# A change to a kernel

A Trainium2 kernel in raw Bass. Each change is traced through the code before it is run; then its result is given, and at the end why.

## The inputs

From the reference program:

~~~python
kernel_name = 'mk_decoder_postln_d2_seqx_r8_f0a696'
~~~

The reference program's inputs, by name, type and shape:

~~~text
x: float32 [2, 256, 256]
ctx_2048: float32 [2, 512, 256]
mask_BxS2_bk0: bool [2, 512]
L0_attn_W_qkv: float32 [768, 256]
L0_attn_W_out: float32 [256, 256]
L0_ffn_gate_w: float32 [8, 256]
L0_ffn_W: float32 [256, 256]
L0_ffn_atoms: float32 [64, 2048]
L0_ffn_expert_atom_weights: float32 [8, 64]
L0_ffn_importance: float32 [8, 2048]
L0_ffn_mask_idx: int32 [2048]
L1_attn_Wq: float32 [256, 256]
L1_attn_Wk: float32 [256, 256]
L1_attn_Wv: float32 [256, 256]
L1_attn_Wo: float32 [256, 256]
L1_xattn_Wq: float32 [256, 256]
L1_xattn_bq: float32 [256]
L1_xattn_Wkv: float32 [256, 512]
L1_xattn_bkv: float32 [512]
L1_xattn_Wp: float32 [256, 256]
L1_xattn_bp: float32 [256]
L1_ffn_w_gate: float32 [256, 64]
L1_ffn_w_shared_up: float32 [256, 128]
L1_ffn_w_shared_down: float32 [64, 256]
L1_ffn_w_up: float32 [64, 256, 64]
L1_ffn_w_down: float32 [64, 32, 256]
~~~

## The kernel

This version passes the check below. Parts that the changes do not touch are left out, as marked.

~~~python
import itertools
import math
from contextlib import ExitStack
import numpy as np
import concourse.bass as bass
from concourse import mybir
from concourse.alu_op_type import AluOpType as ALU
ACT = mybir.ActivationFunctionType
AX = mybir.AxisListType
F32 = mybir.dt.float32
BF16 = mybir.dt.bfloat16
F16 = mybir.dt.float16
I32 = mybir.dt.int32
I16 = mybir.dt.int16
U32 = mybir.dt.uint32
U16 = mybir.dt.uint16
U8 = mybir.dt.uint8
P = 128
B, S, D = 2, 256, 256
N = B * S
TT = N // P
DC = D // P
M = 512
MT = M // P
KT = B * MT
EPS_LN = 1e-5
EPS_LIN = 1e-9
E0, NA, NS = 8, 64, 2048
SJ = NS // P
H1, DH1 = 32, 8
HU = 4
UC = P // (HU * DH1)
HX, DHX = 16, 16
PAIR = 2 * DHX
KW = 64
E1, HE, HS, TOPK, CAP = 64, 32, 64, 6, 128
EG = P // HE
NG = E1 // EG
MASKED = -1.0e30
LOWEST = -3.0e38
ROUND = 12582912.0
STAGES = 6
HEADS = (0, 3, 4, 7, 2, 1, 6, 5, 8, 11, 12, 15, 10, 9, 14, 13)
TINY16 = 2.0 ** -24
UP_PARTS = 8
AHEAD = 6
PX = 4
PT = 6
SHARE = ((2, 6), 9)
GROUP = 4
EARLY = 2
TRASH = D * D
NORM_AT = 14
def build(nc, t, out):
    with ExitStack() as ctx:
        def sb(name, shape, dt=F32):
            return ctx.enter_context(nc.sbuf_tensor(name, shape, dt))
        sems = {}
        def sem(name):
            if name not in sems:
                sems[name] = ctx.enter_context(nc.semaphore(name))
            return sems[name]
        ps = ctx.enter_context(nc.psum_tensor("ps", [P, 8 * 512], F32))
        def bank(k, n=1):
            return ps[:, 512 * k:512 * (k + n)]
# ... lines 66 to 75 left out
        ctxT = sb("ctxT", [P, DC, B * M])
        ctx_tok = sb("ctx_tok", [P, KT, D])
        mask_u8 = sb("mask_u8", [P, B, M], U8)
        mask_add = sb("mask_add", [P, B, M])
# ... lines 80 to 99 left out
        ones_b = sb("ones_b", [P, P], BF16)
        keep_state = sb("keep_state", [P, N])
        iota_row = sb("iota_row", [P, D])
        part_id = sb("part_id", [P, DC])
        window = sb("window", [P, 2, 4 * P], BF16)
        zero = sb("zero", [P, 1])
        settled = sb("settled", [P, 1])
        head_of = sb("head_of", [P, UC, HU])
        head_sel = sb("head_sel", [P, HU])
        head_rows = sb("head_rows", [H1, D])
        small = sb("small", [P, 2048])
        area = {"a": sb("area_a", [P, 12288]), "b": sb("area_b", [P, 14336])}
        taken = {"small": 0}
        area["small"] = small
        def carve(where, at, shape, dt=F32, rows=P):
            words = math.prod(shape) * mybir.dt.size(dt) // 4
            assert at + words <= area[where].shape[1], (where, at, shape)
            v = area[where][0:rows, at:at + words]
            if dt != F32:
                v = v.bitcast(dt)
            if len(shape) == 2:
                v = v.rearrange("p (a b) -> p a b", a=shape[0])
            if len(shape) == 3:
                v = v.rearrange("p (a b c) -> p a b c", a=shape[0], b=shape[1])
            return v
        def tiny(shape, dt=F32):
            v = carve("small", taken["small"], shape, dt)
            taken["small"] += (math.prod(shape) * mybir.dt.size(dt) + 3) // 4
            return v
        exp_kq = [carve("a", 0, [2, N]), carve("b", 16 * N, [2, N])]
        relu_kq = [carve("a", 2 * N, [2, N]), carve("b", 18 * N, [2, N])]
        phi_k = carve("a", 4 * N, [N])
        kv = carve("a", 5 * N, [N])
        kv_sum = carve("a", 6 * N, [N])
        k_sum = carve("a", 7 * N, [N])
        phi_q = carve("a", 8 * N, [N])
        den = carve("a", 9 * N, [N])
        num = carve("a", 10 * N, [N])
        lin = carve("a", 11 * N, [DC, N])
        s2 = carve("a", 8 * N, [TT, M])
        p2 = carve("a", 0, [TT, M])
        pT2 = carve("a", 4 * M, [TT, MT, P])
        mx2, nb2, z2, rz2 = tiny([TT]), tiny([TT]), tiny([TT]), tiny([TT])
        atoms = carve("b", 0, [NS], rows=NA)
        idx_row = carve("b", NS, [NS], I32)
        same = carve("b", 2 * NS, [SJ, GROUP * P], BF16)
        same_tri = carve("b", 20 * N, [SJ, P], BF16)
        apart = carve("b", 22 * N, [2, GROUP * P])
        imp = carve("b", 24 * N, [SJ * E0])
        w_rest = carve("b", 24 * N + SJ * E0, [SJ, E0])
        w_parts = carve("b", 24 * N + 2 * SJ * E0, [SJ, 3 * E0], BF16)
        clean = carve("b", 25 * N, [(TRASH + NS) * E0 // (4 * P)])
        deltas = nc.dram_tensor("deltas", (TRASH + NS, E0), F32).ap()
        raw = carve("b", 4 * NS, [DC, D * E0])
        delta = carve("b", 2 * NS, [DC, E0, D])
        idx_col = sb("idx_col", [P, SJ], I32)
        entry_w = sb("entry_w", [P, SJ, E0])
        idx_low, idx_high, place = tiny([SJ], I32), tiny([SJ], I32), tiny([SJ], U32)
        idx_f, idx_neg, at_trash, offset, later, last_one = (tiny([SJ]) for _ in range(6))
        mix = tiny([NA])[0:E0]
        mix_z = tiny([3])[0:E0]
        mixT = tiny([E0])[0:NA]
        logit0, top0 = tiny([TT, E0]), tiny([TT, 8])
        idx0, idx0f = tiny([TT, 8], U32), tiny([TT, 8])
        gap0, exp0, w20, w10 = tiny([TT]), tiny([TT]), tiny([TT]), tiny([TT])
        hot0, hot1, gate0 = tiny([TT, E0]), tiny([TT, E0]), tiny([TT, E0])
        qT1 = carve("b", 18 * N, [DC, N])
        kT1 = carve("a", 2 * N, [DC, HU, N])
        v1 = carve("a", 10 * N, [TT * H1 // HU * HU, HU * DH1])
        p1 = carve("a", 18 * N, [2, 8 * P])
        pT1 = carve("b", 20 * N, [4, 8 * P])
        attT1 = carve("b", 12 * N, [2, DC, P])
        rzT1 = carve("b", 13 * N, [P], rows=H1)
        nmx1, z1, rz1 = tiny([2, 2 * HU]), tiny([TT, H1]), tiny([TT, H1])
        vTx = carve("a", 13 * N, [DC, B * M])
        kx = carve("a", 17 * N, [KT, D])
        ks = carve("a", 6 * N, [2, D])
        kres = carve("a", 7 * N, [2, D])
        kstack = carve("a", 8 * N, [2, HX * KW], BF16)
        vr = carve("b", 22 * N, [B * M])
        ivT = carve("a", 22 * N, [DC, B * M], BF16)
        kTx = carve("b", 0, [HX // 2, B * M], BF16)
        px = carve("b", 8 * N, [PX, B * M], I16)
        ivh = carve("b", 14 * N, [KT * HX, PAIR], F16)
        qstack = carve("a", 0, [TT, HX * KW], BF16)
        qTx = carve("b", 18 * N, [HX // 2, 2, N], BF16)
        qx = carve("a", 10 * N, [TT, D])
        pair_rows = sb("pair_rows", [HX, D])
        rzTx = sb("rzTx", [HX, P])
        attTx = sb("attTx", [P, 2, DC, P])
        kam, ksc, krs = tiny([KT, HX]), tiny([KT, HX]), tiny([KT, HX])
        vam, vsc, vrs, vup = tiny([DC]), tiny([DC]), tiny([DC]), tiny([DC])
        qam, qsc, qrs = tiny([TT, HX]), tiny([TT, HX]), tiny([TT, HX])
        mxx, nbx = tiny([TT * HX]), tiny([TT * HX])
        zx, rzx = tiny([TT, HX]), tiny([TT, HX])
        sx = carve("a", DC * E1 * 2 * HE, [3, B * M])
        pTx = [carve(where, at + k * KT * P // 2, [KT * P], I16)
               for where, at in (("a", DC * E1 * 2 * HE + 3 * B * M), ("b", 26 * N), ("b", 12 * N)) for k in range(2)]
        w_up = carve("a", 0, [DC, 2, E1 * HE])
        w_down = carve("a", DC * E1 * 2 * HE, [NG, D])
        gate1T = carve("b", 0, [N], rows=E1)
        silu = carve("b", N, [2, N])
        gated = carve("b", 18 * N, [AHEAD, N])
        gate_rows = carve("b", 24 * N, [4, N])
        gates_out = nc.dram_tensor("gates_out", (E1, N), F32).ap()
        hidden = carve("b", 5 * N, [2, N])
        shared = carve("b", 7 * N, [N], rows=HS)
        score1 = carve("b", 8 * N, [TT, E1])
        hot = carve("b", 8 * N + TT * E1, [TOPK, E1])
        picked = carve("b", 8 * N + TT * E1 + TOPK * E1, [TT, E1])
        picked_b = carve("b", 8 * N + 2 * TT * E1 + TOPK * E1, [TT, E1], BF16)
        gate1 = carve("b", 8 * N + 3 * TT * E1 + TOPK * E1, [TT, E1])
        base = 8 * N + 4 * TT * E1 + TOPK * E1
        silu_shared = carve("b", base + N, [N], rows=HS)
        top1, idx1, idx1f = tiny([TT, 8]), tiny([TT, 8], U32), tiny([TT, 8])
        sum1, rsum1 = tiny([TT]), tiny([TT])
        def proj(i):
            return bank(6 + i // 2)[:, D * (i % 2):D * (i % 2) + D]
        def s2_bank(i):
            return bank(i if i < 3 else 5)
        def kx_bank(k):
            return bank(k % 2 + (1 if k >= EARLY else 0))[:, 0:D]
        def nth(n, i):
            return TT * (n - 1) + i + 1
        def by_scalar(u):
            return u % SHARE[1] in SHARE[0]
        def unit5(u):
            return u // HX, HEADS[u % HX]
        def before5(u, by_act):
            return sum(by_scalar(k) == by_act for k in range(u))
        def turned_by_dma(eng, u):
            n = before5(u, False)
            eng.wait_ge(sem(f"turned_{n % PX}"), 16 * (n // PX + 1))
        def px_free(eng, u):
            if by_scalar(u):
                eng.wait_ge(sem("pTx_ps"), before5(u + 1, True))
            else:
                turned_by_dma(eng, u)
        def pTx_free(eng, u):
            if u >= PT:
                eng.wait_ge(sem("ox_ps"), (u - PT) // 2 + 1)
        def pTx_ready(eng, u):
            if by_scalar(u):
                eng.wait_ge(sem("pTx_act"), before5(u + 1, True))
            else:
                turned_by_dma(eng, u)
        items1 = [(i, c, hh, gp) for i in range(TT) for c in range(DC) for hh in range(1 + i % 2) for gp in range(2)]
        first1 = [next(n for n, x in enumerate(items1) if x[0] == i) for i in range(TT)] + [len(items1)]
        def blocks1(n):
            i, c, hh, gp = items1[n]
            nk = 1 + i % 2
            return [(j, b) for j in range(hh * HU // nk, (hh + 1) * HU // nk) for b in range(nk)]
        def scores1(n):
            return bank(2 * (n % 2), 2)
        block = ctx.enter_context(nc.Block())
        def linker(eng, name):
            count = [0]
            def link(ins):
                count[0] += 1
                ins.then_inc(sem(name), 1)
                eng.wait_ge(sem(name), count[0])
            return link
        @block.sync
        def _(sp):
            def load(name, dst, src, of=None):
                sp.dma_start(dst, src).then_inc(sem("in_" + (of or name)), 16)
# ... lines 266 to 302 left out
            if STAGES >= 6:
# ... lines 304 to 307 left out
                for u in range(TT * HX):
                    if not by_scalar(u):
                        n = before5(u, False)
                        sp.wait_ge(sem("px_ready"), u + 1)
                        pTx_free(sp, u)
                        sp.dma_start_transpose(out=pTx[u % PT].rearrange("p (k q) -> p k q", k=KT),
                                               in_=px[:, u % PX, :]).then_inc(sem(f"turned_{n % PX}"), 16)
                    if u % 6 == 5 and loaded < UP_PARTS:
# ... lines 316 to 333 left out
        def _(pool):
            link = linker(pool, "pool_chain")
            def select(buf, pattern, base, mult, op, fill):
                return pool.affine_select(out=buf, in_=buf, compare_op=op, fill=fill, base=base,
                                          pattern=pattern, channel_multiplier=mult)
# ... lines 339 to 370 left out
            def linear_numerator(c):
                pool.wait_ge(sem("sums_ready"), c + 1)
                if c:
                    pool.wait_ge(sem("lin_ready"), c)
                pool.tensor_tensor(out=num, in0=phi_q, in1=kv_sum, op=ALU.mult).then_inc(sem("num_ready"), 1)
            def inverse_deviation(n, i):
                pool.wait_ge(sem("var_ready"), nth(n, i))
                link(pool.tensor_scalar(var_eps[:, i:i + 1], meanvar[:, i, 1:2], EPS_LN, None, ALU.add))
                pool.tensor_tensor(out=rstd[:, i:i + 1], in0=var_eps[:, i:i + 1], in1=minus_half[:, i:i + 1],
                                   op=ALU.pow).then_inc(sem("rstd_ready"), 1)
            def earlier_or_self(g):
                if g == 0:
                    pool.wait_ge(sem("same_dve"), GROUP)
                else:
                    pool.wait_ge(sem("same_act"), GROUP * g)
                own = slice(GROUP * g, GROUP * (g + 1))
                pool.affine_select(out=same_tri[:, own, :], in_=same[:, own, 0:P], compare_op=ALU.is_ge, fill=0.0, base=0,
                                   pattern=[[0, GROUP], [1, P]], channel_multiplier=-1).then_inc(sem("tri_ready"), 1)
            def scatter(j):
                if j % (SJ // 2) == 0:
                    pool.wait_ge(sem("place_ready"), j // (SJ // 2) + 1)
                if j == 0:
                    pool.wait_ge(sem("deltas_cleared"), 16)
                elif j % GROUP == 0:
                    pool.wait_ge(sem("scattered"), 16 * j)
                pool.indirect_dma_start(out=deltas, out_offset=bass.IndirectOffsetOnAxis(ap=place[:, j:j + 1], axis=0),
                                        in_=entry_w[:, j, :], in_offset=None, compute_op=ALU.add).then_inc(sem("scattered"), 16)
# ... lines 398 to 421 left out
            for n in range(1, STAGES + 1):
# ... lines 423 to 447 left out
                for i in range(TT - 1 if n == 5 else 0, TT):
# ... lines 449 to 451 left out
                    if n == 2 and i == 1:
                        scatter(3 * GROUP - 1)
                    if n == 3 and GROUP + 2 * i < KT:
                        stack_keys(GROUP + 2 * i)
                        stack_keys(GROUP + 2 * i + 1)
# ... lines 457 to 461 left out
        def _(act):
# ... lines 463 to 465 left out
            def same_entries(j):
                if j == GROUP:
                    act.wait_ge(sem("idx_f_ready"), 1)
                    act.wait_ge(sem("in_idx_row_1"), 16)
                wide = (GROUP - j % GROUP) * P
                link(act.activation(apart[:, j % 2, 0:wide], idx_row[:, j * P:j * P + wide], ACT.Square, bias=idx_neg[:, j:j + 1]))
                act.activation(same[:, j, 0:wide], apart[:, j % 2, 0:wide], ACT.Relu, scale=-1.0, bias=1.0,
                               accum_out=later[:, j:j + 1]).then_inc(sem("same_act"), 1)
            def take_keys(k):
                act.wait_ge(sem("kx_ps"), k + 1)
                act.activation(kx[:, k, :], kx_bank(k), ACT.Copy).then_inc(sem("kx_out"), 1)
# ... lines 477 to 493 left out
            for v in range(DC * B):
# ... lines 495 to 498 left out
                for j in itertools.islice(chunk, 2):
                    same_entries(j)
            for k in range(EARLY):
                take_keys(k)
            def to_xT(n):
                for i in range(TT):
                    act.wait_ge(sem("xT_ps"), nth(n, i))
                    slot = bank(4 + i % 2)[:, 0:D].rearrange("p (c t) -> p c t", c=DC)
                    act.activation(xT[n % 2][:, :, i * P:(i + 1) * P], slot, ACT.Copy).then_inc(sem("xT_ready"), 1)
            def stage2():
                for i in range(TT):
                    act.wait_ge(sem("nb2_ready"), i + 1)
                    act.activation(p2[:, i, :], s2[:, i, :], ACT.Exp, bias=nb2[:, i:i + 1], scale=1.0 / 16,
                                   accum_out=z2[:, i:i + 1]).then_inc(sem("p2_ready"), 1)
                    if i:
                        evac2(i - 1)
                evac2(TT - 1)
            def evac2(i):
                act.wait_ge(sem("pT2_ps"), i + 1)
                act.activation(pT2[:, i].rearrange("p k q -> p (k q)"), bank(4 + i % 2), ACT.Copy).then_inc(sem("pT2_ready"), 1)
            def take_kTx(k):
                act.wait_ge(sem("kTx_ps"), k + 1)
                act.activation(kTx[:, :, k * P:(k + 1) * P], bank(4 + k % 2).bitcast(BF16).rearrange("p (c t) -> p c t", c=HX // 2),
                               ACT.Copy).then_inc(sem("kTx_ready"), 1)
            def stage3():
                act.wait_ge(sem("gap0_ready"), 1)
                act.activation(exp0, gap0, ACT.Exp).then_inc(sem("exp0_ready"), 1)
                for k in range(EARLY, KT):
                    take_keys(k)
                for pair in range(E0 // 2):
                    for c in range(DC):
                        act.wait_ge(sem(f"deltas_{c}"), 16)
                        act.activation(delta[:, c, 2 * pair:2 * pair + 2, :],
                                       raw[:, c, :].rearrange("p (r e) -> p e r", e=E0)[:, 2 * pair:2 * pair + 2, :],
                                       ACT.Copy).then_inc(sem("delta_ready"), 1)
                for k in range(KT):
                    take_kTx(k)
            def stage4():
                for c in range(DC):
                    act.wait_ge(sem("qk1_ps"), 2 * c + 2)
                    act.wait_ge(sem("head_sel_ready"), 1)
                    for j in range(HU):
                        a = act.activation(kT1[:, c, j, :], bank(2 * c + 1), ACT.Copy, scale=head_sel[:, j:j + 1])
                    a.then_inc(sem("kT1_ready"), 1)
                for n, (i, c, hh, gp) in enumerate(items1):
                    nk = 1 + i % 2
                    act.wait_ge(sem("max1_ready"), n + 1)
                    if n >= 2:
                        act.wait_ge(sem("pT1_ps"), 2 * (n - 1))
                    heads = [(g, j) for g in (2 * gp, 2 * gp + 1) for j in range(hh * HU // nk, (hh + 1) * HU // nk)]
                    for x, (g, j) in enumerate(heads):
                        h = HU * (c * UC + g) + j
                        a = act.activation(p1[:, n % 2, x * nk * P:(x + 1) * nk * P], scores1(n)[:, x * nk * P:(x + 1) * nk * P],
                                           ACT.Exp, bias=nmx1[:, n % 2, x:x + 1], accum_out=z1[:, i, h:h + 1])
                        if x % (len(heads) // 2) == len(heads) // 2 - 1:
                            a.then_inc(sem("p1_ready"), 1)
# ... lines 555 to 580 left out
            def evac_px(u):
                n = before5(u + 1, True)
                act.wait_ge(sem("pTx_ps"), n)
                pTx_free(act, u)
                act.activation(pTx[u % PT], bank(4 + n % 2).bitcast(I16), ACT.Copy).then_inc(sem("pTx_act"), 1)
            def evac_sums(i):
                act.wait_ge(sem("ox_ps"), HX // 2 * (i + 1))
                if i >= 2:
                    act.wait_ge(sem("proj5"), i - 1)
                for c in range(DC):
                    a = act.activation(attTx[:, i % 2, c, :], bank(6 + i % 2)[:, c * P:(c + 1) * P], ACT.Copy,
                                       scale=vup[:, c:c + 1])
                a.then_inc(sem("sumsx_out"), 1)
            def evac_z(i):
                act.wait_ge(sem("rzTx_ps"), i + 1)
                act.activation(rzTx[:], bank(6 + i % 2)[0:HX, 0:P], ACT.Copy).then_inc(sem("rzTx_ready"), 1)
# ... lines 597 to 599 left out
                def silu_of(g):
                    act.wait_ge(sem("up_ps"), g + 1)
                    if g >= 2:
                        act.wait_ge(sem("gated_ready"), g - 1)
                    act.activation(silu[:, g % 2, :], bank(g % 2), ACT.Silu).then_inc(sem("silu_ready"), 1)
# ... lines 605 to 620 left out
        def _(pe):
            def dense(dst, lhsT, rhs, start=True, stop=True, **kw):
                for c in range(DC):
                    mm = pe.matmul(dst, lhsT(c), rhs(c), start=start and c == 0, stop=stop and c == DC - 1, **kw)
                return mm
# ... lines 626 to 667 left out
            def keys(k):
                if k >= 2:
                    pe.wait_ge(sem("kx_out"), k - 1)
                dense(kx_bank(k), lambda d: ctxT[:, d, k * P:(k + 1) * P], lambda d: wkvx[:, d, 0:D]).then_inc(sem("kx_ps"), 1)
            pe.wait_ge(sem("vTx_ready"), DC * B)
            pe.wait_ge(sem("in_w_out0"), 16)
            for c in range(DC):
                pe.wait_ge(sem("lin_ready"), c + 1)
                for i in range(TT):
                    mm = pe.matmul(proj(i), lin[:, c, i * P:(i + 1) * P], w_out0[:, c, :], start=c == 0 and i % 2 == 0,
                                   stop=c == DC - 1, skip_group_check=True)
                    if c == DC - 1:
                        mm.then_inc(sem("proj1"), 1)
            for k in range(EARLY):
                keys(k)
            def transpose_x(n, tiles=range(TT)):
                for i in tiles:
                    pe.wait_ge(sem("x_ready"), nth(n, i))
                    if n == 3 and i == 0:
                        pe.wait_ge(sem("kTx_ready"), KT)
                    if i >= 2:
                        pe.wait_ge(sem("xT_ready"), nth(n, i - 2))
                    for c in range(DC):
                        mm = pe.transpose(bank(4 + i % 2)[:, c * P:(c + 1) * P], x_tok[n % 2][:, i, c * P:(c + 1) * P], ident[:])
                    mm.then_inc(sem("xT_ps"), 1)
            def tile_of(n, i):
                return lambda c: xT[n % 2][:, c, i * P:(i + 1) * P]
            def stage2():
                pe.wait_ge(sem("kx_out"), EARLY)
                transpose_x(1, [0, 1])
                for i in range(TT):
# ... lines 699 to 724 left out
            def stage3():
                pe.wait_ge(sem("in_w_router0"), 16)
                pe.wait_ge(sem("in_w_ffn0"), 16)
                pe.wait_ge(sem("nb2_ready"), TT)
                for i in range(TT):
                    pe.wait_ge(sem("xT_ready"), nth(2, i))
                    mm = dense(bank(0)[:, E0 * i:E0 * (i + 1)], tile_of(2, i), lambda c: w_router0[:, c, :])
                mm.then_inc(sem("logit0_ps"), 1)
                for k in range(EARLY, KT):
                    keys(k)
                for i in range(TT):
                    dense(proj(i), tile_of(2, i), lambda c: w_ffn0[:, c, :]).then_inc(sem("proj3"), 1)
                def turn_keys(k):
                    pe.wait_ge(sem("kstack_ready"), k + 1)
                    if k >= 2:
                        pe.wait_ge(sem("kTx_ready"), k - 1)
                    for c in range(HX // 2):
                        mm = pe.transpose(bank(4 + k % 2).bitcast(BF16)[:, c * P:(c + 1) * P], kstack[:, k % 2, c * P:(c + 1) * P], ident_b[:])
                    mm.then_inc(sem("kTx_ps"), 1)
                pe.wait_ge(sem("logit0_taken"), 1)
                pe.wait_ge(sem("kx_out"), KT)
                for y in range(TT * E0 // 2):
                    i, pair = divmod(y, E0 // 2)
                    pe.wait_ge(sem("delta_ready"), DC * min(y + 1, E0 // 2))
                    if y >= 4:
                        pe.wait_ge(sem("y_used"), y - 3)
                    dense(bank(y % 4), tile_of(2, i),
                          lambda c: delta[:, c, 2 * pair:2 * pair + 2, :].rearrange("p e r -> p (e r)")).then_inc(sem("y_ps"), 1)
                    if y % 2:
                        turn_keys(y // 2)
            def stage4():
# ... lines 756 to 762 left out
                for c in range(DC):
                    for k in range(KT):
                        mm = pe.transpose(bank(6 + c).bitcast(BF16)[:, k * P:(k + 1) * P], ivT[:, c, k * P:(k + 1) * P], ident_b[:])
                    mm.then_inc(sem("iv_ps"), 1)
# ... lines 767 to 782 left out
                def turn(n):
                    for x in range(2):
                        pe.wait_ge(sem("p1_ready"), 2 * n + x + 1)
                        if n:
                            pe.wait_ge(sem("pT1_ready"), 2 * n + x - 1)
                        for y in range(4):
                            mm = pe.transpose(bank(4 + x)[:, y * P:(y + 1) * P], p1[:, n % 2, (4 * x + y) * P:(4 * x + y + 1) * P], ident[:])
                        mm.then_inc(sem("pT1_ps"), 1)
# ... lines 791 to 807 left out
                def turn_z(i):
                    pe.wait_ge(sem("rz1_ready"), i + 1)
                    if i:
                        pe.wait_ge(sem("res4_ready"), i)
                    pe.transpose(bank(7)[0:H1, 0:P], rz1[:, i, :], ident[:]).then_inc(sem("rzT1_ps"), 1)
                def spread_z(i):
                    pe.wait_ge(sem("rzT1_ready"), i + 1)
                    for c in range(DC):
                        mm = pe.matmul(bank(7)[:, (1 + c) * P:(2 + c) * P], head_rows[:, c * P:(c + 1) * P], rzT1,
                                       start=True, stop=True)
                    mm.then_inc(sem("zf1_ps"), 1)
                def project(i):
                    pe.wait_ge(sem("att1_ready"), i + 1)
                    dense(bank(7)[:, 0:D], lambda c: attT1[:, i % 2, c, :], lambda c: wo1[:, c, :]).then_inc(sem("proj4"), 1)
# ... lines 822 to 843 left out
            def stage5():
# ... lines 845 to 859 left out
                pe.wait_ge(sem("qTx_odd"), HX // 2)
                pe.wait_ge(sem("kTx_ready"), KT)
                pe.wait_ge(sem("qx_ready"), TT // 2)
                units = TT * HX
                def scores(u):
                    i, h = unit5(u)
                    if u >= 2:
                        pe.wait_ge(sem("maxx_ready"), u - 1)
                    for half in range(2):
                        mm = pe.matmul(bank(2 * (u % 2) + half), qTx[:, h // 2, h % 2, i * P:(i + 1) * P],
                                       kTx[:, h // 2, half * 512:(half + 1) * 512], start=True, stop=True)
                    mm.then_inc(sem("sx_ps"), 1)
                def turn(u):
                    n = before5(u + 1, True)
                    pe.wait_ge(sem("px_ready"), u + 1)
                    if n > 2:
                        pe.wait_ge(sem("pTx_act"), n - 2)
                    for k in range(KT):
                        mm = pe.transpose(bank(4 + n % 2).bitcast(BF16)[:, k * P:(k + 1) * P],
                                          px[:, u % PX, k * P:(k + 1) * P].bitcast(BF16), ident_b[:])
                    mm.then_inc(sem("pTx_ps"), 1)
                def apply(m):
# ... lines 882 to 887 left out
                    first = m % 4 < 2
                    for k in range(KT):
                        for dst, h, p in two:
                            mm = pe.matmul(dst, ivh[:, k * HX + h, :], p[:, k * P:(k + 1) * P],
                                           start=first and k == 0, stop=not first and k == KT - 1)
                    mm.then_inc(sem("ox_ps"), 1)
                def turn_z(i):
                    pe.wait_ge(sem("rzx_ready"), i + 1)
                    pe.wait_ge(sem("sumsx_out"), i + 1)
                    pe.transpose(bank(6 + i % 2)[0:HX, 0:P], rzx[:, i, :], ident[:]).then_inc(sem("rzTx_ps"), 1)
                def spread_z(i):
                    pe.wait_ge(sem("rzTx_ready"), i + 1)
                    for c in range(DC):
                        mm = pe.matmul(bank(6 + i % 2)[:, D + c * P:D + (c + 1) * P], pair_rows[:, c * P:(c + 1) * P], rzTx[:],
                                       start=True, stop=True)
                    mm.then_inc(sem("zfx_ps"), 1)
                def project(i):
                    pe.wait_ge(sem("attx_ready"), i + 1)
                    dense(bank(6 + i % 2)[:, 0:D], lambda c: attTx[:, i % 2, c, :], lambda c: wpx[:, c, :]).then_inc(sem("proj5"), 1)
# ... lines 907 to 933 left out
                def up(g):
                    if g >= 2:
                        pe.wait_ge(sem("gated_ready"), g - 1)
                    xs = lambda c: xT[1][:, c, :]
                    rows = slice(P * g, P * (g + 1))
                    dense(bank(g % 2), lambda c: w_up[:, c, 0, rows], xs)
                    dense(bank(2 + g % 2), lambda c: w_up[:, c, 1, rows], xs).then_inc(sem("up_ps"), 1)
# ... lines 941 to 956 left out
                def down(g):
                    pe.wait_ge(sem("hidden_ready"), g + 1)
                    for i in range(TT):
                        mm = pe.matmul(proj(i), hidden[:, g % 2, i * P:(i + 1) * P], w_down[:, g, :],
                                       start=g == 0 and i % 2 == 0, stop=g == NG - 1, skip_group_check=True)
                        if g == NG - 1:
                            mm.then_inc(sem("proj6"), 1)
                    if g < NG - 1:
                        mm.then_inc(sem("hidden_used"), 1)
# ... lines 966 to 982 left out
        def _(dve):
            link = linker(dve, "dve_chain")
            TS, TTN, STT = dve.tensor_scalar, dve.tensor_tensor, dve.scalar_tensor_tensor
# ... lines 986 to 994 left out
            def same_entries(j):
                wide = (GROUP - j % GROUP) * P
                TS(same[:, j, 0:wide], idx_row.bitcast(U16)[:, 2 * j * P:2 * (j * P + wide):2], idx_f[:, j:j + 1], 0.0,
                   ALU.is_equal, ALU.add, accum_out=later[:, j:j + 1]).then_inc(sem("same_dve"), 1)
            def weigh_entries():
                dve.wait_ge(sem("imp_ready"), 1)
                link(TS(imp, imp, 1.0, None, ALU.add))
                link(dve.reciprocal(imp, imp))
                dve.wait_ge(sem("entry_ps"), 1)
                link(TTN(out=entry_w[:].rearrange("p j e -> p (j e)"), in0=bank(2)[:, 0:SJ * E0], in1=imp, op=ALU.mult))
                link(dve.tensor_copy(w_parts[:, :, 0:E0], entry_w[:]))
                link(TTN(out=w_rest, in0=entry_w[:], in1=w_parts[:, :, 0:E0], op=ALU.subtract))
                link(dve.tensor_copy(w_parts[:, :, E0:2 * E0], w_rest))
                TTN(out=w_parts[:, :, 2 * E0:3 * E0], in0=w_rest, in1=w_parts[:, :, E0:2 * E0], op=ALU.subtract).then_inc(sem("w_parts_ready"), 1)
            def places():
                dve.wait_ge(sem("first_const_ready"), 1)
                TS(idx_low, idx_col[:], D - 1, None, ALU.bitwise_and)
                link(TS(idx_high, idx_col[:], D.bit_length() - 1, None, ALU.logical_shift_right))
                link(STT(out=offset, in0=idx_low, scalar=float(D), in1=idx_high, op0=ALU.mult, op1=ALU.add))
                link(TTN(out=offset, in0=offset, in1=at_trash, op=ALU.subtract))
            def place_entries(half):
                mine = slice(SJ // 2 * half, SJ // 2 * (half + 1))
                counts = bank(3)[:, 3 * E0 * SJ:3 * E0 * SJ + SJ]
                parts = bank(3)[:, 0:3 * E0 * SJ].rearrange("p (j k e) -> p j e k", k=3, e=E0)
                dve.wait_ge(sem("summed_ps"), half + 1)
                dve.wait_ge(sem("same_act"), SJ // 2 * (half + 1) - GROUP)
                link(TTN(out=last_one[:, mine], in0=counts[:, mine], in1=later[:, mine], op=ALU.is_equal))
                link(TTN(out=offset[:, mine], in0=offset[:, mine], in1=last_one[:, mine], op=ALU.mult))
                dve.tensor_reduce(entry_w[:, mine, :], parts[:, mine], AX.X, ALU.add)
                TTN(out=place[:, mine], in0=offset[:, mine], in1=at_trash[:, mine], op=ALU.add).then_inc(sem("place_ready"), 1)
            def mask_rows():
                dve.wait_ge(sem("in_mask"), 16)
                link(TS(mask_add[:], mask_u8[:], 1.0, None, ALU.min))
                link(dve.tensor_reduce(valid[:], mask_add[:], AX.X, ALU.max))
                link(TS(mask_add[:], mask_add[:], -1.0, -16 * MASKED, ALU.add, ALU.mult))
            places()
            dve.wait_ge(sem("in_idx_row_0"), 16)
            for j in range(GROUP):
                same_entries(j)
            dve.wait_ge(sem("first_const_ready"), 1)
            for c in range(DC):
                if c:
                    weigh_entries()
                dve.wait_ge(sem("exp_ready"), 2 * c + 1)
                link(STT(out=phi_k, in0=exp_kq[c][:, 0, :], scalar=1.0, in1=relu_kq[c][:, 0, :], op0=ALU.min, op1=ALU.add))
                dve.wait_ge(sem("qkv_ps"), 3 * c + 2)
                link(TTN(out=kv, in0=phi_k, in1=bank(3 * c + 1), op=ALU.mult))
                if c:
                    dve.wait_ge(sem("num_ready"), c)
                dve.tensor_tensor_scan(kv_sum, keep_state[:], kv, 0.0, ALU.mult, ALU.add)
                link(dve.tensor_tensor_scan(k_sum, keep_state[:], phi_k, 0.0, ALU.mult, ALU.add))
                if c:
                    place_entries(0)
                dve.wait_ge(sem("exp_ready"), 2 * c + 2)
                STT(out=phi_q, in0=exp_kq[c][:, 1, :], scalar=1.0, in1=relu_kq[c][:, 1, :], op0=ALU.min,
                    op1=ALU.add).then_inc(sem("phi_ready"), 1)
                dve.wait_ge(sem("phi_ready"), c + 1)
                link(TTN(out=den, in0=phi_q, in1=k_sum, op=ALU.mult))
                TS(den, den, EPS_LIN, None, ALU.add).then_inc(sem("sums_ready"), 1)
                dve.wait_ge(sem("sums_ready"), c + 1)
                link(dve.reciprocal(den, den))
                dve.wait_ge(sem("num_ready"), c + 1)
                TTN(out=lin[:, c, :], in0=num, in1=den, op=ALU.mult).then_inc(sem("lin_ready"), 1)
            def norm_stats(n, i):
                link(dve.bn_stats(stats[:, i, :], res[:, i, :]))
                dve.bn_aggr(meanvar[:, i, :], stats[:, i, :]).then_inc(sem("var_ready"), 1)
            def norm_scale(n, i):
                dve.wait_ge(sem("rstd_ready"), nth(n, i))
                TS(x_tok[n % 2][:, i, :], res[:, i, :], meanvar[:, i, 0:1], rstd[:, i:i + 1],
                   ALU.subtract, ALU.mult).then_inc(sem("x_ready"), 1)
            def norm(n, residual):
                for i in range(TT):
                    residual(i)
                    norm_stats(n, i)
                    if i:
                        norm_scale(n, i - 1)
                norm_scale(n, TT - 1)
            def projected(n, i):
                dve.wait_ge(sem(f"proj{n}"), 2 * (i // 2) + 2)
            def residual1(i):
                projected(1, i)
                dve.wait_ge(sem("in_x"), 16)
                link(STT(out=res[:, i, :], in0=proj(i), scalar=16 ** -0.5, in1=x_tok[0][:, i, :], op0=ALU.mult, op1=ALU.add))
            def stage2():
                mask_rows()
                for i in range(TT):
                    if i == 2:
                        place_entries(1)
                    dve.wait_ge(sem("s2_ps"), i + 1)
                    link(dve.tensor_tensor_reduce(s2[:, i, :], s2_bank(i), mask_add[:, i // (TT // B), :], 1.0, LOWEST,
                                                  ALU.add, ALU.max, mx2[:, i:i + 1]))
                    TS(nb2[:, i:i + 1], mx2[:, i:i + 1], -1.0 / 16, None, ALU.mult).then_inc(sem("nb2_ready"), 1)
                quantise_values(0)
                for i in range(TT):
                    dve.wait_ge(sem("p2_ready"), i + 1)
                    link(dve.reciprocal(rz2[:, i:i + 1], z2[:, i:i + 1]))
                    link(TS(rz2[:, i:i + 1], rz2[:, i:i + 1], valid[:, i // (TT // B):i // (TT // B) + 1], None, ALU.mult))
            def quantise(am, sc, rs):
                link(TS(sc, am, 1.0 / 127, 1e-8, ALU.mult, ALU.max))
                link(dve.reciprocal(rs, sc))
            def quantise_keys(k):
                z = kx[:, k, :]
                heads = z.rearrange("p (h d) -> p h d", h=HX)
                dve.wait_ge(sem("kx_out"), k + 1)
                link(TTN(out=z, in0=z, in1=bkx[:], op=ALU.add))
                link(dve.tensor_reduce(kam[:, k, :], heads, AX.X, ALU.max, apply_absolute_value=True))
                quantise(kam[:, k, :], ksc[:, k, :], krs[:, k, :])
                link(TTN(out=heads, in0=heads, in1=krs[:, k, :].unsqueeze(2).broadcast_to([P, HX, DHX]), op=ALU.mult))
                link(TS(z, z, ROUND, ROUND, ALU.add, ALU.subtract))
                TS(z, z, 127.0, -127.0, ALU.min, ALU.max).then_inc(sem("kr_ready"), 1)
            def quantise_values(c):
                dve.wait_ge(sem("vTx_ready"), B * (c + 1))
                link(dve.tensor_reduce(vam[:, c:c + 1], vTx[:, c, :], AX.X, ALU.max, apply_absolute_value=True))
                quantise(vam[:, c:c + 1], vsc[:, c:c + 1], vrs[:, c:c + 1])
                link(TS(vup[:, c:c + 1], vsc[:, c:c + 1], 1.0 / TINY16, None, ALU.mult))
                link(TS(vr, vTx[:, c, :], vrs[:, c:c + 1], ROUND, ALU.mult, ALU.add))
                link(TS(vr, vr, ROUND, 127.0, ALU.subtract, ALU.min))
                link(TS(ivT[:, c, :], vr, -127.0, None, ALU.max))
            def residual2(i):
                if i == 2:
                    quantise_keys(0)
                projected(2, i)
                link(STT(out=res[:, i, :], in0=proj(i), scalar=rz2[:, i:i + 1], in1=x_tok[1][:, i, :], op0=ALU.mult, op1=ALU.add))
            def residual(n):
                def add(i):
                    projected(n, i)
                    link(TTN(out=res[:, i, :], in0=proj(i), in1=x_tok[(n - 1) % 2][:, i, :], op=ALU.add))
                return add
            def residual3(i):
                if i == 1:
                    quantise_values(1)
                projected(3, i)
                link(TTN(out=res[:, i, :], in0=proj(i), in1=x_tok[0][:, i, :], op=ALU.add))
                for y in range(E0 // 2 * i, E0 // 2 * (i + 1)):
                    dve.wait_ge(sem("y_ps"), y + 1)
                    e = 2 * (y % (E0 // 2))
                    link(STT(out=res[:, i, :], in0=bank(y % 4)[:, 0:D], scalar=gate0[:, i, e:e + 1], in1=res[:, i, :],
                             op0=ALU.mult, op1=ALU.add))
                    STT(out=res[:, i, :], in0=bank(y % 4)[:, D:2 * D], scalar=gate0[:, i, e + 1:e + 2], in1=res[:, i, :],
                        op0=ALU.mult, op1=ALU.add).then_inc(sem("y_used"), 1)
                    dve.wait_ge(sem("y_used"), y + 1)
            def stage3():
                quantise_keys(1)
                dve.wait_ge(sem("logit0_ps"), 1)
                TS(logit0.rearrange("p i e -> p (i e)"), bank(0)[:, 0:TT * E0], -50.0, 50.0, ALU.max, ALU.min).then_inc(sem("logit0_taken"), 1)
                dve.wait_ge(sem("logit0_taken"), 1)
                for i in range(TT):
                    last = dve.max(top0[:, i, :], logit0[:, i, :])
                link(last)
                for i in range(TT):
                    last = dve.max_index(idx0[:, i, :], top0[:, i, :], logit0[:, i, :])
                link(last)
                TTN(out=gap0, in0=top0[:, :, 1], in1=top0[:, :, 0], op=ALU.subtract).then_inc(sem("gap0_ready"), 1)
                link(dve.tensor_copy(idx0f, idx0))
                ids = iota_row[:, 0:E0].unsqueeze(1).broadcast_to([P, TT, E0])
                for k, hot_k in ((0, hot0), (1, hot1)):
                    link(TTN(out=hot_k, in0=idx0f[:, :, k:k + 1].broadcast_to([P, TT, E0]), in1=ids, op=ALU.is_equal))
                dve.wait_ge(sem("exp0_ready"), 1)
                link(TS(w10, exp0, 1.0, None, ALU.add))
                link(dve.reciprocal(w10, w10))
                link(TTN(out=w20, in0=w10, in1=exp0, op=ALU.mult))
                for hot_k, w in ((hot0, w10), (hot1, w20)):
                    link(TTN(out=hot_k, in0=hot_k, in1=w.unsqueeze(2).broadcast_to([P, TT, E0]), op=ALU.mult))
                link(TTN(out=gate0, in0=hot0, in1=hot1, op=ALU.add))
                for k in range(EARLY, KT):
                    quantise_keys(k)
            def stage4():
                dve.wait_ge(sem("const_ready"), 1)
                link(dve.tensor_reduce(head_sel[:], head_of[:].rearrange("p g j -> p j g"), AX.X, ALU.add))
                dve.sem_inc(sem("head_sel_ready"), 1)
                for c in range(DC):
                    dve.wait_ge(sem("qk1_ps"), 2 * c + 1)
                    TS(qT1[:, c, :], bank(2 * c), DH1 ** -0.5, None, ALU.mult).then_inc(sem("qT1_ready"), 1)
                dve.wait_ge(sem("v1_cleared"), 1)
                units_v = v1.rearrange("p (t j) w -> p t j w", j=HU)
                for k in range(TT // 2):
                    dve.wait_ge(sem("v1_ps"), 2 * k + 2)
                    heads = bank(4 + k).rearrange("p (t j d) -> p t j d", j=HU, d=DH1)
                    for j in range(HU):
                        v = dve.tensor_copy(units_v[:, 2 * k * (H1 // HU):2 * (k + 1) * (H1 // HU), j, j * DH1:(j + 1) * DH1],
                                            heads[:, :, j, :])
                    v.then_inc(sem("v1_ready"), 1)
                def maxima(n):
                    nk = 1 + items1[n][0] % 2
                    dve.wait_ge(sem("s1_ps"), n + 1)
                    if n >= 2:
                        dve.wait_ge(sem("p1_ready"), 2 * (n - 1))
                    dve.tensor_reduce(nmx1[:, n % 2, 0:8 // nk], scores1(n).rearrange("p (h k) -> p h k", k=nk * P),
                                      AX.X, ALU.max, negate=True).then_inc(sem("max1_ready"), 1)
                def evacuate(n):
                    if n >= 4:
                        dve.wait_ge(sem("o1_ps"), n // 2 - 1)
                    for x in range(2):
                        dve.wait_ge(sem("pT1_ps"), 2 * n + x + 1)
                        dve.tensor_copy(pT1[:, n % 4, 4 * x * P:4 * (x + 1) * P], bank(4 + x)).then_inc(sem("pT1_ready"), 1)
                def invert_z(i):
                    dve.wait_ge(sem("p1_ready"), 2 * first1[i + 1])
                    dve.reciprocal(rz1[:, i, :], z1[:, i, :]).then_inc(sem("rz1_ready"), 1)
                def take_sums(i):
                    dve.wait_ge(sem("o1_ps"), first1[i + 1] // 2)
                    dve.tensor_copy(attT1[:, i % 2].rearrange("p c q -> p (c q)"), bank(6)[:, 0:D]).then_inc(sem("sums1_out"), 1)
                def take_z(i):
                    dve.wait_ge(sem("rzT1_ps"), i + 1)
                    dve.tensor_copy(rzT1, bank(7)[0:H1, 0:P]).then_inc(sem("rzT1_ready"), 1)
                def normalise(i):
                    dve.wait_ge(sem("zf1_ps"), i + 1)
                    dve.wait_ge(sem("sums1_out"), i + 1)
                    a = attT1[:, i % 2].rearrange("p c q -> p (c q)")
                    TTN(out=a, in0=bank(7)[:, P:P + D], in1=a, op=ALU.mult).then_inc(sem("att1_ready"), 1)
                def add(i):
                    dve.wait_ge(sem("proj4"), i + 1)
                    TTN(out=res[:, i, :], in0=bank(7)[:, 0:D], in1=x_tok[1][:, i, :], op=ALU.add).then_inc(sem("res4_ready"), 1)
                    dve.wait_ge(sem("res4_ready"), i + 1)
                maxima(0)
                dve.wait_ge(sem("iv_ps"), DC)
                maxima(1)
                dve.wait_ge(sem("ivh_cleared"), 1)
                for c in range(DC):
                    dve.wait_ge(sem("iv_ps"), c + 1)
                    src = bank(6 + c).bitcast(BF16).rearrange("p (k g j d) -> p k g j d", k=KT, j=2, d=DHX)
                    dst = ivh.rearrange("p (k c g j) (l d) -> p k c g j l d", k=KT, c=DC, j=2, l=2)
                    for j in range(2):
                        v = dve.tensor_copy(dst[:, :, c, :, j, j, :], src[:, :, :, j, :])
                    v.then_inc(sem("ivtok_ready"), 1)
                for n in range(len(items1)):
                    for i in range(TT - 1):
                        if n == first1[i + 1] + 1:
                            take_sums(i)
                        if n == first1[i + 1] + 2:
                            take_z(i)
                        if n == first1[i + 1] + 3:
                            normalise(i)
                    if n + 2 < len(items1):
                        maxima(n + 2)
                    evacuate(n)
                    for i in range(TT - 1):
                        if n == first1[i + 1]:
                            invert_z(i)
                        if n == first1[i + 1] + 4:
                            add(i)
                            norm_stats(4, i)
                        if n == first1[i + 1] + 5:
                            norm_scale(4, i)
                invert_z(TT - 1)
                take_sums(TT - 1)
                take_z(TT - 1)
# ... lines 1241 to 1270 left out
                def maximum(u):
                    dve.wait_ge(sem("sx_ps"), u + 1)
                    i, h = unit5(u)
                    if u >= 3:
                        dve.wait_ge(sem("px_ready"), u - 2)
                    dve.tensor_tensor_reduce(sx[:, u % 3, :], bank(2 * (u % 2), 2), zero[:].broadcast_to([P, B * M]),
                                             qsc[:, i, h:h + 1], LOWEST, ALU.add, ALU.max,
                                             mxx[:, u:u + 1]).then_inc(sem("maxx_ready"), 1)
                def invert_z(i):
                    dve.wait_ge(sem("px_ready"), HX * (i + 1))
                    dve.reciprocal(rzx[:, i, :], zx[:, i, :]).then_inc(sem("rzx_ready"), 1)
                def normalise(i):
                    dve.wait_ge(sem("zfx_ps"), i + 1)
                    a = attTx[:, i % 2].rearrange("p c q -> p (c q)")
                    TTN(out=a, in0=bank(6 + i % 2)[:, D:2 * D], in1=a, op=ALU.mult).then_inc(sem("attx_ready"), 1)
                def add(i):
                    dve.wait_ge(sem("proj5"), i + 1)
                    dve.wait_ge(sem("bias_added"), 1)
                    TTN(out=res[:, i, :], in0=bank(6 + i % 2)[:, 0:D], in1=x_tok[0][:, i, :], op=ALU.add).then_inc(sem("res5_ready"), 1)
                    dve.wait_ge(sem("res5_ready"), i + 1)
# ... lines 1291 to 1324 left out
                def gate(g):
                    dve.wait_ge(sem("silu_ready"), g + 1)
                    TTN(out=gated[:, g % AHEAD, :], in0=bank(2 + g % 2), in1=silu[:, g % 2, :], op=ALU.mult).then_inc(sem("gated_ready"), 1)
# ... lines 1328 to 1364 left out
    def rows(v, shape):
        return np.broadcast_to(v, (P,) + shape)
# ... lines 1367 to 1385 left out
def kernel(**inputs):
# ... lines 1387 to 1392 left out
    for name, a in _layout({k: _np.asarray(v) for k, v in inputs.items()}).items():
        a = _np.ascontiguousarray(a)
        arrays[f"in_{name}_dram"] = a
        tensors[name] = nc.dram_tensor(f"in_{name}_dram", a.shape, _mybir.dt.from_np(a.dtype), kind="ExternalInput").ap()
    out = nc.dram_tensor("out_0_dram", (N, D), _mybir.dt.float32, kind="ExternalOutput").ap()
# ... lines 1398 to 1401 left out
~~~

## The check

Each version is built for the chip and then run in the instruction-level simulator with its race detector on. The run must end, and the outputs must be finite and agree with the reference within bounds. A version can fail by a data race, a semaphore race, a deadlock, NaN or inf, wrong values, a read of memory that it has not written, or a refusal by the build. The simulator fills memory that was never written with NaN and refuses most reads of bytes that still belong to an earlier tile.

## Change 1, to the kernel above

~~~diff
--- before.py
+++ after.py
@@ -176,7 +176,7 @@
         ks = carve("a", 6 * N, [2, D])
         kres = carve("a", 7 * N, [2, D])
         kstack = carve("a", 8 * N, [2, HX * KW], BF16)
-        vr = carve("b", 22 * N, [B * M])
+        vr = carve("a", 10 * N, [B * M])
         ivT = carve("a", 22 * N, [DC, B * M], BF16)
         kTx = carve("b", 0, [HX // 2, B * M], BF16)
         px = carve("b", 8 * N, [PX, B * M], I16)
@@ -1084,7 +1084,6 @@
                     link(dve.tensor_tensor_reduce(s2[:, i, :], s2_bank(i), mask_add[:, i // (TT // B), :], 1.0, LOWEST,
                                                   ALU.add, ALU.max, mx2[:, i:i + 1]))
                     TS(nb2[:, i:i + 1], mx2[:, i:i + 1], -1.0 / 16, None, ALU.mult).then_inc(sem("nb2_ready"), 1)
-                quantise_values(0)
                 for i in range(TT):
                     dve.wait_ge(sem("p2_ready"), i + 1)
                     link(dve.reciprocal(rz2[:, i:i + 1], z2[:, i:i + 1]))
@@ -1111,8 +1110,6 @@
                 link(TS(vr, vr, ROUND, 127.0, ALU.subtract, ALU.min))
                 link(TS(ivT[:, c, :], vr, -127.0, None, ALU.max))
             def residual2(i):
-                if i == 2:
-                    quantise_keys(0)
                 projected(2, i)
                 link(STT(out=res[:, i, :], in0=proj(i), scalar=rz2[:, i:i + 1], in1=x_tok[1][:, i, :], op0=ALU.mult, op1=ALU.add))
             def residual(n):
@@ -1134,7 +1131,7 @@
                         op0=ALU.mult, op1=ALU.add).then_inc(sem("y_used"), 1)
                     dve.wait_ge(sem("y_used"), y + 1)
             def stage3():
-                quantise_keys(1)
+                quantise_keys(0)
                 dve.wait_ge(sem("logit0_ps"), 1)
                 TS(logit0.rearrange("p i e -> p (i e)"), bank(0)[:, 0:TT * E0], -50.0, 50.0, ALU.max, ALU.min).then_inc(sem("logit0_taken"), 1)
                 dve.wait_ge(sem("logit0_taken"), 1)
@@ -1156,8 +1153,9 @@
                 for hot_k, w in ((hot0, w10), (hot1, w20)):
                     link(TTN(out=hot_k, in0=hot_k, in1=w.unsqueeze(2).broadcast_to([P, TT, E0]), op=ALU.mult))
                 link(TTN(out=gate0, in0=hot0, in1=hot1, op=ALU.add))
-                for k in range(EARLY, KT):
+                for k in range(1, KT):
                     quantise_keys(k)
+                quantise_values(0)
             def stage4():
                 dve.wait_ge(sem("const_ready"), 1)
                 link(dve.tensor_reduce(head_sel[:], head_of[:].rearrange("p g j -> p j g"), AX.X, ALU.add))
~~~

### Trace

1. Hunks in order.
 - `vr` moves from area b at 22N to area a at 10N.
 - `quantise_values(0)` leaves `stage2`, touching `vTx`, `vr`, `ivT` and `vam/vsc/vrs/vup`.
 - `quantise_keys(0)` leaves `residual2(2)`.
 - `stage3` opens with `quantise_keys(0)` instead of `quantise_keys(1)`.
 - Its later loop becomes `range(1, KT)` and is followed by `quantise_values(0)`.

2. Sizes. N = 512 and B*M = 1024 words, so `vr` fills 2N words. In area a that is 5120..6144, inside 12288; the `carve` assertion holds. It stays a float32 SBUF operand for the vector engine, so legality does not change.

3. Which tenants of area a meet 10N..12N?
 - `s2` is 8N..12N, so its tiles 2 and 3 overlap.
 - `num` is 10N..11N and `lin` is 11N..13N.
 - `v1` has 128*32 = 4096 words, 10N..18N.
 - `qx` is 10N..12N and `w_up` is 0..16N.
 - `kstack` holds 2*1024 bf16 = 1024 words, 8N..10N, and ends exactly where `vr` starts.
 - `vTx` starts at 13N, `kx` at 17N, and `ivT` is 22N..24N.

4. Can scalar-engine reads of `s2` tiles 2 and 3 still be open when `vr` is written? The readers are the Exp instructions with `.then_inc(sem("p2_ready"), 1)`. The vector engine runs `dve.wait_ge(sem("p2_ready"), i + 1)` up to 4 in `stage2`, before `stage3` starts. The increments sit on the reading instructions themselves, so those reads are complete.

5. `num` and `lin` are older. The last `lin` readers are the c = 1 matmuls of projection 1; `residual1` waits `proj1` for 2 and then 4. `num` is read on the vector engine before `lin_ready`. The `s2` writes came later again and are linked. Nothing from stage 1 remains open.

6. Later tenants: can `v1` be cleared while `vr` is live? The clear is in an omitted part of the Pool code. The known facts are that `v1` also covers all of `vTx`, whose c = 1 half is read by `quantise_values(1)` in `residual3(1)`, unchanged. The `vr` steps after that read are linked, and the next cross-engine signal following them is `var_ready` for tile 1. A whole clear ordered after the `vTx` read by such a signal also follows `vr`. The printed lines show no earlier clear of 10N..12N. `qx` and `w_up` belong to later stages.

7. Does `vTx[:, 0]` survive until its later reader? 13N..15N is overlapped only by `v1` and the much later `w_up`; `lin` ends at 13N. `dve.wait_ge(sem("vTx_ready"), B * (c + 1))` moves with the call and still asks for 2. The PE has its own `vTx_ready` wait, so removing the early vector wait exposes no printed reader.

8. `raw` is b 16N..24N, holding the old `vr` place. By the end of `stage3`, the incoming deltas could occupy 22N..24N, but the move takes `vr` out of there. `quantise_values(1)` writes area a as well, so the c = 1 share of `raw` is untouched.

9. Key counts. Before: k = 0, 1, then 2..7. After: 0, then 1..7. Each k occurs once, in order, and `kr_ready` reaches 8. Key 0 needs `kx_out` 1, produced by `take_keys(0)` before scalar `stage2`. Key 1 needs 2; the last needs 8. Scalar reaches 3 to 8 after `gap0_ready`, which the vector engine increments before the long loop. PE `keys(2..7)` wait only on `kx_out`.

10. Does delaying `kr_ready` = 1 make a cycle? PE `turn_keys(0)` at y = 1 waits `kstack_ready` 1. All eight quantisations precede `residual3(0)`, which first needs `y_ps`, so vector work cannot wait on a turn before supplying the keys. Pool keys 4 and 5 follow tile 0 of norm 3, keys 6 and 7 tile 1. The placement of `stack_keys(0..3)` is omitted: a call before norm 2's last `rstd_ready` would block. But `ks` and `kres` (6N..8N) cover `pT2` tiles 2 and 3, still read for projection 2, making a norm 3 placement the consistent reading.

11. Same-engine order. `quantise_keys(7)` ends unlinked on `kx`; `quantise_values(0)` first reads `vTx`, disjoint. Its later steps are linked, including `ivT`. `quantise_values(1)` reuses `vr` only after those links. The removed stage 2 block was not producing `rz2`; its reciprocal and mask steps keep their links. `ivT` tile 0 is now written before `residual3(0)`, ahead of tile 1's unchanged write.

12. `vup[:, 0]` is read in `evac_sums` of stage 5, far later. The arithmetic is identical.

13. No printed line yields a fault. The riskiest access is the first write of `vr` over `s2` tiles 2 and 3, closed by `dve.wait_ge(sem("p2_ready"), i + 1)` at 4. The hidden Pool placement is the remaining uncertainty; the forecast is a pass.

Verdict before the run: it passes the check (chance of passing: 77 in 100).

### Result

The version passed the check. It also gave the right result on a Trainium2 chip.

## Why change 1 passed

A near version failed with a data race:

~~~text
RaceCondition: Single-core race (core 0)
WRITE(area_b) without proper synchronization with prior op READ(area_b) which is Activation instruction #66, but this WRITE is only synchronized with Activation instructions through #64.
Prior Instruction I-851 : ACT Activation wait:S[deltas_1]>=16 out=[dt.float32@area_b_set+6144:[[14336, 128], [1, 512]]] in=[dt.float32@area_b_set+10240:[[14336, 128], [1, 2], [8, 256]], 0, 1, 0] func=ActivationFunctionType.Copy  update:S[delta_ready]++1
[cut]
~~~

From that version to this one:

~~~diff
--- before.py
+++ after.py
@@ -177,5 +177,5 @@
         kres = carve("a", 7 * N, [2, D])
         kstack = carve("a", 8 * N, [2, HX * KW], BF16)
-        vr = carve("b", 22 * N, [B * M])
+        vr = carve("a", 10 * N, [B * M])
         ivT = carve("a", 22 * N, [DC, B * M], BF16)
         kTx = carve("b", 0, [HX // 2, B * M], BF16)
~~~

The place that could break is the scratch `vr`. `raw = carve("b", 4 * NS, [DC, D * E0])` fills area b words 8192..12288, so its c = 1 half is 10240..12288. The old `vr` at 22 * N took words 11264..12288 of that half.

With `quantise_values(0)` moved to the end of `stage3`, the vector engine waits for none of the scalar engine's `delta` copies before it writes `vr`. The near version shows this. The prior instruction, I-851, reads area_b at 10240 and writes 6144, which is `raw` and `delta` at c = 1, pair 0. The racing write is likely the first `TS(vr, ...)`, since the message does not name it.

`vr = carve("a", 10 * N, [B * M])` takes the scratch off `raw`. Its new words 5120..6144 were last tiles 2 and 3 of `s2`. The scalar engine's reads of those end before `dve.wait_ge(sem("p2_ready"), i + 1)` passes at 4.

The old kernel put `quantise_values(0)` in `stage2`. Its `quantise_values(1)` followed `residual3(0)`, whose `y_ps` wait of 4 implies `delta_ready` at 8, all copies done. The rule comes from the message and the code: a write over another engine's read needs a wait that covers that read.

The trace in hindsight. The forecast was right. Step 8 decided it: it placed `raw` at 16N..24N and said the move "takes `vr` out of there", and step 4 closed the new home with `p2_ready` at 4. Step 8 stopped short of naming the scalar copies that read `raw`, and step 13 ranked the `s2` overlap as the riskiest access. One statement in step 6 is false: the next cross-engine signal after the `vr` steps of `quantise_values(1)` is not `var_ready` for tile 1 but `y_used` at 5, which `residual3(1)` increments and the PE waits for before y = 8. It too comes after the linked `vr` steps, so the forecast does not suffer. Step 6 leaned on the left-out clear of `v1`, and step 10 inferred the left-out placement of `stack_keys(0..3)`. The pass settles both for the simulator: the run ended and no race was found. The chip run gave the right result.

To carry over. When a block that uses carved scratch is moved later in a kernel, list which other engines' buffers hold those words at the new time, and find the wait that covers their last read, or check that the scratch moved to words whose last reader is already waited for.
